# A change to a kernel

A Trainium2 kernel in Tile for eight cores. Each change is traced through the code before it is run; then its result is given, and at the end why.

## The inputs

From the reference program:

~~~python
kernel_name = 'mk_prb_d1_jaxref_r4_aa847f'
_drawn_inputs = setup_float32
def setup_float32(seed: int=0):
    np.random.seed(seed)
    _w = jnp.asarray
    def _L0_attn_setup():
        import jax, jax.numpy as jnp
        import numpy as np
        import math
        THETA = 500.0
        SCALE = 1.0
        NUM_HEADS = 16
        def apply_rope(t, theta=THETA, scale=SCALE):
            D = t.shape[-1]
            L = t.shape[-2]
            half = D // 2
            freqs = 1.0 / theta ** (jnp.arange(half, dtype=jnp.float32) / half)
            angles = scale * jnp.arange(L, dtype=jnp.float32)[:, None] * freqs[None, :]
            cos = jnp.cos(angles)
            sin = jnp.sin(angles)
            t1, t2 = (t[..., :half], t[..., half:])
            return jnp.concatenate([t1 * cos - t2 * sin, t1 * sin + t2 * cos], axis=-1)
        key = jax.random.key(0)
        k1, k2, k3 = jax.random.split(key, 3)
        B, L, Dm = (2, 1024, 256)
        x = jax.random.normal(k1, (B, L, Dm), dtype=jnp.float32)
        w_qkv = jax.random.normal(k2, (Dm, 3 * Dm), dtype=jnp.float32) * (1.0 / math.sqrt(Dm))
        b_qkv = jnp.zeros((3 * Dm,), dtype=jnp.float32)
        w_out = jax.random.normal(k3, (Dm, Dm), dtype=jnp.float32) * (1.0 / math.sqrt(Dm))
        b_out = jnp.zeros((Dm,), dtype=jnp.float32)
        return {'x': x, 'w_qkv': w_qkv, 'b_qkv': b_qkv, 'w_out': w_out, 'b_out': b_out}
    _L0_attn_in = _L0_attn_setup()
    def _L0_ffn_setup():
        import jax, jax.numpy as jnp
        import numpy as np
        B, S, D, T = (4, 1024, 256, 8)
        key = jax.random.key(0)
        k1, k2, k3, k4 = jax.random.split(key, 4)
        x = jax.random.normal(k1, (B, S, D), dtype=jnp.float32)
        tile_sigs = jax.random.normal(k2, (T, D), dtype=jnp.float32)
        bound = 1.0 / np.sqrt(D)
        W = jax.random.uniform(k3, (T, D, D), minval=-bound, maxval=bound, dtype=jnp.float32)
        b = jax.random.uniform(k4, (T, D), minval=-bound, maxval=bound, dtype=jnp.float32)
        return {'x': x, 'tile_sigs': tile_sigs, 'W': W, 'b': b}
    _L0_ffn_in = _L0_ffn_setup()
    _d = {'L0_attn_x': _L0_attn_in['x'], 'L0_attn_w_qkv': _L0_attn_in['w_qkv'], 'L0_attn_b_qkv': _L0_attn_in['b_qkv'], 'L0_attn_w_out': _L0_attn_in['w_out'], 'L0_attn_b_out': _L0_attn_in['b_out'], 'L0_ffn_tile_sigs': _L0_ffn_in['tile_sigs'], 'L0_ffn_W': _L0_ffn_in['W'], 'L0_ffn_b': _L0_ffn_in['b']}
    _x0 = _d['L0_attn_x']
    _d['L0_attn_x'] = jax.random.normal(jax.random.fold_in(jax.random.key(0), 1), (2, 2048, 256), dtype=_x0.dtype)
    del _x0
    return _d
def setup_float32(seed=0):
    import zlib
    import numpy as np
    out = dict(_drawn_inputs(seed))
    spreads = {'L0_attn_b_qkv': (0.0, 0.1), 'L0_attn_b_out': (0.0, 0.1)}
    factors = {}
    for name, (base, spread) in spreads.items():
        noise = np.random.default_rng([zlib.crc32(name.encode()), seed]).standard_normal(out[name].shape)
        drawn = base * np.exp(spread * noise) if base else spread * noise
        out[name] = jnp.asarray(drawn.astype(out[name].dtype))
    for name, factor in factors.items():
        out[name] = (out[name] * factor).astype(out[name].dtype)
    return out
def setup_inputs():
    return {k: jnp.asarray(v).astype(jnp.bfloat16) for k, v in setup_float32(0).items()}
~~~

## The kernel

This version passes the check below.

~~~python
import numpy as np
import ml_dtypes
from contextlib import ExitStack
import concourse.bass as bass
import concourse.tile as tile
from concourse import mybir
from concourse.replica_groups import get_cc_xor_peer_info
dt = mybir.dt
A = mybir.AluOpType
AF = mybir.ActivationFunctionType
BF = dt.bfloat16
F32 = dt.float32
PSUM = bass.MemoryType.PSUM
ET = mybir.EngineType
L = 2048
D = 256
H = 16
NCH = 4
QB = 256
SAFE = 57600.0
BLK = ((0, 256), (256, 128), (384, 128))
NB = len(BLK)
def input_shard_spec():
    return {"L0_attn_x": ("core_a", None, None)}
def _rope_table():
    half = 8
    freqs = (1.0 / np.float32(500.0) ** (np.arange(half, dtype=np.float32) / np.float32(half))).astype(np.float32)
    ang = (np.arange(L, dtype=np.float32)[:, None] * freqs[None, :]).astype(np.float32)
    cos, sin = np.cos(ang), np.sin(ang)
    i = np.arange(128) % 8
    blk = (np.arange(128) % 32) // 8
    tab = np.empty((NCH, 128, 512), np.float32)
    for g in range(NCH):
        tok = np.concatenate([g * 512 + 4 * np.arange(128) + j for j in range(4)])
        c, s = cos[tok].T[i], sin[tok].T[i]
        b = blk[:, None]
        tab[g] = np.where(b < 2, c, np.where(b == 2, s, -s))
    return tab.astype(ml_dtypes.bfloat16)
def _rope_sum():
    m = np.zeros((128, 128), np.float32)
    for s in range(4):
        for i in range(8):
            for ob, ibs in ((0, (0, 3)), (1, (1, 2)), (2, (1, 2)), (3, (0, 3))):
                for ib in ibs:
                    m[32 * s + 8 * ib + i, 32 * s + 8 * ob + i] = 1.0
    return m.astype(ml_dtypes.bfloat16)
def kernel(tc, ins, outs):
    nc = tc.nc
    x = ins["L0_attn_x"][0]
    wqkv = ins["L0_attn_w_qkv"]
    bqkv = ins["L0_attn_b_qkv"]
    wout = ins["L0_attn_w_out"]
    bout = ins["L0_attn_b_out"]
    sigs = ins["L0_ffn_tile_sigs"]
    W = ins["L0_ffn_W"]
    fb = ins["L0_ffn_b"]
    out = outs[0]
    tk_d = nc.inline_tensor(_rope_table(), name="ropetab")
    cm = np.zeros((128, 416), np.float32)
    cm[:, 0:128] = np.eye(128)
    cm = cm.astype(ml_dtypes.bfloat16)
    even = (np.arange(128) // 32) % 2 == 0
    cm[:, 128:256] = _rope_sum() * even
    cm[:, 256:384] = _rope_sum() * ~even
    cm[:, 384:416] = (np.arange(128)[:, None] // 32) == (np.arange(32)[None, :] % 4)
    cm_d = nc.inline_tensor(cm, name="cmats")
    im = np.zeros((128, 16), np.float32)
    im[:, 0:8] = np.arange(8)
    im[:, 8] = np.arange(128) % 32 >= 16
    im[:, 10] = 1e-5
    for h in range(4):
        im[:, 12 + h] = np.arange(128) // 32 == h
    iota_d = nc.inline_tensor(im, name="iota8")
    with ExitStack() as es:
        cp = es.enter_context(tc.tile_pool(name="const", bufs=1))
        wk = es.enter_context(tc.tile_pool(name="work", bufs=2))
        pp = es.enter_context(tc.tile_pool(name="pbuf", bufs=7))
        ps = es.enter_context(tc.tile_pool(name="ps", bufs=2, space=PSUM))
        pa = es.enter_context(tc.tile_pool(name="pa", bufs=2, space=PSUM))
        pacc = es.enter_context(tc.tile_pool(name="pacc", bufs=1, space=PSUM))
        def aux(shape=(128, 512), dtype=F32):
            return pa.tile(list(shape), dtype, name="aux", tag="aux")
        es.enter_context(tc.manual_schedule(engines={ET.PE, ET.DVE, ET.Pool, ET.Activation}))
        pid = nc.sync.partition_id()
        xs = [cp.tile([128, 4, D], BF, name=f"xs{g}") for g in range(NCH)]
        tk = [cp.tile([128, 512], BF, name=f"tk{g}") for g in range(NCH)]
        chunk = [(pid + g) % 4 for g in range(NCH)]
        def load_x(g):
            nc.sync.dma_start(out=xs[g][:], in_=x[bass.ds(chunk[g] * 512, 512), :].rearrange("(p j) d -> p j d", j=4))
        def load_tk(g):
            nc.sync.dma_start(out=tk[g][:], in_=tk_d[bass.ds(chunk[g], 1), :, :][0])
        cmt = cp.tile([128, 416], BF, name="cmt")
        ident = cmt[:, 0:128]
        rsum = [cmt[:, 128:256], cmt[:, 256:384]]
        bones = cmt[:, 384:416]
        wq_s = cp.tile([128, 2, 768], BF, name="wq_s")
        bq1 = cp.tile([1, 768], BF, name="bq1")
        im_s = cp.tile([128, 16], F32, name="im_s")
        iota = im_s[:, 0:8]
        load_x(0)
        nc.scalar.dma_start(out=wq_s[:, :, 0:512], in_=wqkv[:, 0:512].rearrange("(c p) n -> p c n", p=128))
        nc.scalar.dma_start(out=bq1[:], in_=bqkv[:].unsqueeze(0))
        nc.scalar.dma_start(out=im_s[:], in_=iota_d[:, :])
        nc.scalar.dma_start(out=cmt[:], in_=cm_d[:, :])
        load_tk(0)
        nc.sync.dma_start(out=wq_s[:, :, 512:768], in_=wqkv[:, 512:768].rearrange("(c p) n -> p c n", p=128))
        warm = cp.tile([128, 512], BF, name="warm")
        nc.vector.memset(warm[:], 1.0)
        ones = cp.tile([128, 128], BF, name="ones_s")
        nc.vector.memset(ones[:], 1.0)
        mhalf = cp.tile([128, 4], F32, name="mhalf")
        nc.gpsimd.memset(mhalf[:], -0.5)
        for g in range(1, NCH):
            load_x(g)
            load_tk(g)
        sg_s = cp.tile([8, D], BF, name="sg_s")
        nc.sync.dma_start(out=sg_s[:], in_=sigs[:, :])
        wo = cp.tile([128, 2, D], BF, name="wo")
        nc.sync.dma_start(out=wo[:], in_=wout[:, :].rearrange("(c p) n -> p c n", p=128))
        w2 = cp.tile([128, 2, 8, D], BF, name="w2")
        for c in range(2):
            nc.sync.dma_start(out=w2[:, c], in_=W[:, c * 128:(c + 1) * 128, :].rearrange("t p e -> p t e"))
        fb9 = cp.tile([128, D], BF, name="fb9")
        ohx = cp.tile([128, 4, 128], BF, name="ohx")
        ohT = cp.tile([128, 4, 128], BF, name="ohT")
        bo1 = cp.tile([1, D], BF, name="bo1")
        vt = [cp.tile([128, 4, H, 32], BF, name=f"vt{g}") for g in range(NCH)]
        kT = [cp.tile([128, 4, 512], BF, name=f"kT{g}") for g in range(NCH)]
        qza = cp.tile([128, 4, 2, 512], BF, name="qza")
        xnT = [cp.tile([128, 2, 512], BF, name=f"xnT{g}") for g in range(NCH)]
        mv0 = cp.tile([128, 4, 2], F32, name="mv0")
        bcol = cp.tile([128, 8], F32, name="bcol")
        wE = cp.tile([128, 2, 2, H, 2, 16], BF, name="wE")
        bE = cp.tile([1, 2, H, 2, 16], BF, name="bE")
        def dup_view(t, off):
            return t[:, off:off + 256].rearrange("p (h i) -> p h i", h=H).unsqueeze(2).to_broadcast([t.shape[0], H, 2, 16])
        for w in range(2):
            nc.gpsimd.tensor_copy(bE[:, w], dup_view(bq1, 256 * w))
        wEf = wE[:].rearrange("p c w h a i -> p c w (h a i)")
        bEf = bE[:].rearrange("p w h a i -> p w (h a i)")
        xnb = [cp.tile([128, 4, D], BF, name=f"xnb{g}") for g in range(NCH)]
        def ln_stats(g, js, mv):
            st = wk.tile([128, 4, 6], F32, name="st")
            for j in js:
                nc.vector.bn_stats(st[:, j], xs[g][:, j])
            for j in js:
                nc.vector.bn_aggr(mv[:, j], st[:, j])
        def ln_pool(g, js, mv):
            a, b = js[0], js[-1] + 1
            n = b - a
            ve = wk.tile([128, 4], F32, name="ve")
            nc.gpsimd.tensor_scalar(ve[:, 0:n], mv[:, a:b, 1], 1.0, 1e-5, A.mult, A.add)
            rstd = wk.tile([128, 4], F32, name="rstd")
            nc.gpsimd.tensor_tensor(rstd[:, 0:n], ve[:, 0:n], mhalf[:, 0:n], A.pow)
            nm = wk.tile([128, 4], F32, name="nm")
            nc.gpsimd.tensor_tensor(nm[:, 0:n], mv[:, a:b, 0], rstd[:, 0:n], A.mult)
            nc.gpsimd.tensor_scalar(nm[:, 0:n], nm[:, 0:n], -1.0, 0.0, A.mult, A.add)
            for i, j in enumerate(js):
                nc.gpsimd.tensor_scalar(xnb[g][:, j], xs[g][:, j], rstd[:, i:i + 1], nm[:, i:i + 1], A.mult, A.add)
        mvg = {g: cp.tile([128, 4, 2], F32, name=f"mvg{g}") for g in range(1, NCH)}
        def ln_steps(g):
            out = [lambda j=j: ln_stats(g, (j,), mvg[g]) for j in range(4)]
            out.append(lambda: (ln_pool(g, range(4), mvg[g]), vones(g)))
            return out
        def transp(dst, src, js):
            n = len(js)
            tp = aux((128, 2, n, 128), BF)
            for c in range(2):
                for i, j in enumerate(js):
                    nc.tensor.transpose(tp[:, c, i], src[:, j, c * 128:(c + 1) * 128], ident)
            nc.vector.tensor_copy(dst[:, :, js[0] * 128:(js[-1] + 1) * 128], tp[:].rearrange("p c j t -> p c (j t)"))
        def proj_k(g, c, t0=0, t1=512):
            kp = aux((128, t1 - t0))
            for dc in range(2):
                nc.tensor.matmul(kp[:], wEf[:, dc, 1, 128 * c:128 * (c + 1)], xnT[g][:, dc, t0:t1], start=dc == 0, stop=dc == 1)
            nc.vector.scalar_tensor_tensor(kT[g][:, c, t0:t1], kp[:], bcol[:, 4 + c:5 + c], tk[g][:, t0:t1], A.add, A.mult)
        qub = {}
        def proj_q(c, b):
            t0, t1 = b * QB, (b + 1) * QB
            qp = aux((128, QB))
            for dc in range(2):
                nc.tensor.matmul(qp[:], wEf[:, dc, 0, 128 * c:128 * (c + 1)], xnT[0][:, dc, t0:t1], start=dc == 0, stop=dc == 1)
            qub[c, b] = cp.tile([128, QB], BF, name=f"qu{c}_{b}")
            nc.vector.scalar_tensor_tensor(qub[c, b][:], qp[:], bcol[:, c:c + 1], tk[0][:, t0:t1], A.add, A.mult)
        def rope_q(c, b, fast=False):
            t0, t1 = b * QB, (b + 1) * QB
            q2 = aux((128, 2, QB))
            for u in range(2):
                nc.tensor.matmul(q2[:, u], rsum[u], qub[c, b][:], start=True, stop=True)
            if fast:
                nc.vector.tensor_copy(qza[:, c, 0, t0:t1], q2[:, 0])
                nc.scalar.copy(qza[:, c, 1, t0:t1], q2[:, 1])
            else:
                nc.vector.tensor_copy(qza[:, c, :, t0:t1], q2[:])
        def proj_v(g, jp):
            vp = aux((128, 2, 256))
            for jj in range(2):
                j = 2 * jp + jj
                for dc in range(2):
                    nc.tensor.matmul(vp[:, jj], xnT[g][:, dc, j * 128:(j + 1) * 128], wq_s[:, dc, 512:768], start=dc == 0, stop=dc == 1)
            (nc.scalar.copy if g == 0 else nc.vector.tensor_copy)(vt[g][:, 2 * jp:2 * jp + 2, :, 0:16], vp[:].rearrange("p j (h i) -> p j h i", h=H))
        def vones(g):
            nc.gpsimd.memset(vt[g][:, :, :, 16:32], 1.0)
        def bias_cols():
            bp = aux((128, 8))
            for w in range(2):
                for c in range(4):
                    nc.tensor.matmul(bp[:, 4 * w + c:4 * w + c + 1], bEf[:, w, 128 * c:128 * (c + 1)], ones[0:1, 0:1], start=True, stop=True)
            nc.vector.tensor_copy(bcol[:], bp[:])
        base = cp.tile([128, 4, D], F32, name="base")
        oh = cp.tile([128, 4, 8], F32, name="oh")
        sT = cp.tile([128, 2, 8], BF, name="sT")
        xT = cp.tile([128, 2, 512], BF, name="xT")
        nmean = cp.tile([128, 4], F32, name="nmean")
        ssum = cp.tile([128, 8], F32, name="ssum")
        sgn = cp.tile([8, D], BF, name="sgn")
        sgl = cp.tile([8, D], BF, name="sgl")
        def ffn_init():
            nc.gpsimd.memset(fb9[:], 0.0)
            nc.gpsimd.memset(ohx[:], 0.0)
            nc.gpsimd.memset(ohx[:, :, 0:1], 1.0)
            nc.sync.dma_start(out=fb9[1:9, :], in_=fb[:, :])
            nc.sync.dma_start(out=bo1[:], in_=bout[:].unsqueeze(0))
            nc.vector.tensor_scalar(sgn[:], sg_s[:], 0.0, None, A.is_gt)
            nc.vector.tensor_scalar(sgl[:], sg_s[:], 0.0, None, A.is_lt)
            nc.vector.tensor_tensor(sgn[:], sgn[:], sgl[:], A.subtract)
        def ffn_sign():
            sp = aux((128, 2, 8), BF)
            for c in range(2):
                nc.tensor.transpose(sp[:, c], sgn[:, c * 128:(c + 1) * 128], ident[0:8, 0:8])
            nc.vector.tensor_copy(sT[:], sp[:])
        scr = cp.tile([128, 4, 8], F32, name="scr")
        m8 = cp.tile([128, 4, 8], F32, name="m8")
        i8 = cp.tile([128, 4, 8], dt.uint32, name="i8")
        fi = cp.tile([128, 4], F32, name="fi")
        def route_a():
            rp = aux((128, 5, 8))
            for c in range(2):
                nc.tensor.matmul(rp[:, 4], ones[:], sT[:, c], start=c == 0, stop=c == 1)
            for j in range(4):
                for c in range(2):
                    nc.tensor.matmul(rp[:, j], xT[:, c, j * 128:(j + 1) * 128], sT[:, c], start=c == 0, stop=c == 1)
            nc.vector.tensor_copy(ssum[:], rp[:, 4])
            nc.vector.tensor_scalar(nmean[:], mv0[:, :, 0], -1.0, None, A.mult)
            for j in range(4):
                nc.vector.scalar_tensor_tensor(scr[:, j], ssum[:], nmean[:, j:j + 1], rp[:, j], A.mult, A.add)
        def route_b():
            for j in range(4):
                nc.vector.max_with_indices(m8[:, j], i8[:, j], scr[:, j])
        def route_c():
            nc.vector.tensor_copy(fi[:], i8[:, :, 0])
            for j in range(4):
                nc.vector.tensor_scalar(oh[:, j], iota, fi[:, j:j + 1], None, A.is_equal)
            nc.vector.tensor_copy(ohx[:, :, 1:9], oh[:])
        def ffn_oht():
            op = aux((128, 4, 128), BF)
            for j in range(4):
                nc.tensor.transpose(op[:, j], ohx[:, j], ident)
            nc.vector.tensor_copy(ohT[:], op[:])
        def ffn_part(j, q):
            yp = aux((128, 2, 256))
            for dc in range(2):
                nc.tensor.matmul(yp[:], xnT[0][:, dc, j * 128:(j + 1) * 128], w2[:, dc, 2 * q:2 * q + 2], start=dc == 0, stop=dc == 1)
            for u in range(2):
                t = 2 * q + u
                prev = xs[0][:, j] if t == 0 else base[:, j]
                nc.vector.scalar_tensor_tensor(base[:, j], yp[:, u], oh[:, j, t:t + 1], prev, A.mult, A.add)
        bvc = cp.tile([128, 2], BF, name="bvc")
        def out_bias_a():
            bvp = aux((128, 2))
            for c in range(2):
                nc.tensor.matmul(bvp[:, c:c + 1], bq1[:, 512 + 128 * c:640 + 128 * c], ones[0:1, 0:1], start=True, stop=True)
            nc.vector.tensor_copy(bvc[:], bvp[:])
        def out_bias_b():
            bop = aux((1, 256))
            for c in range(2):
                nc.tensor.matmul(bop[:], bvc[:, c:c + 1], wo[:, c], start=c == 0, stop=c == 1)
            nc.vector.tensor_tensor(fb9[0:1, :], bop[:], bo1[:], A.add)
        def tiles_of(qn, jp):
            return (2 * jp, 2 * jp + 1) if qn == 256 else (0, 1, 2, 3)
        def attn_unit(b, g, c, jp, sp):
            q0, qn = BLK[b]
            sc = ps.tile([128, 1024], F32, name="slot", tag="slot")
            for t, j in enumerate(tiles_of(qn, jp)):
                for r in range(2):
                    nc.tensor.matmul(
                        sc[:, r * 512 + t * qn:r * 512 + (t + 1) * qn],
                        kT[g][64 * r:64 * r + 64, c, j * 128:(j + 1) * 128],
                        qza[64 * r:64 * r + 64, c, sp, q0:q0 + qn],
                        start=True, stop=True, tile_position=(64 * r, 0))
            p = pp.tile([128, 1024], BF, name="pexp")
            nc.scalar.activation(p[:], sc[:], AF.Exp, scale=0.25)
            return p
        def attn_pv(acc, p2, b, g, c, jp):
            qn = BLK[b][1]
            for t, j in enumerate(tiles_of(qn, jp)):
                for s in range(4):
                    u = s // 2
                    nc.tensor.matmul(
                        acc[32 * s:32 * s + 32, c * qn:(c + 1) * qn],
                        vt[g][:, j, 4 * c + s],
                        p2[s % 2][:, u * 512 + t * qn:u * 512 + (t + 1) * qn],
                        start=(g == 0 and j == 0 and c * qn % 512 == 0),
                        stop=(g == NCH - 1 and j == 3),
                        tile_position=(0, 32 * s), skip_group_check=True)
        oN = {}
        aSb = {}
        def grab(acc, b, c):
            qn = BLK[b][1]
            aSb[b, c] = cp.tile([128, qn], BF, name=f"aS{b}_{c}")
            nc.vector.tensor_copy(aSb[b, c][:], acc[:, c * qn:(c + 1) * qn])
        def norm_c(b, *cs):
            nh = BLK[b][1] // 128
            n = len(cs)
            tp = aux((128, n, nh, 128), BF)
            for i, c in enumerate(cs):
                for h in range(nh):
                    nc.tensor.transpose(tp[:, i, h], aSb[b, c][:, h * 128:(h + 1) * 128], ident)
            rl = wk.tile([128, n, nh, 4], F32, name="rl")
            if cs[0] == 0:
                oN[b] = cp.tile([128, nh, 4, 4, 16], BF, name=f"oN{b}")
            tv = tp[:].rearrange("p n h (s e) -> p (n h s) e", s=4)
            rv_ = rl[:].rearrange("p n h s -> p (n h s)")
            nc.vector.reciprocal(rv_, tv[:, :, 16])
            for i, c in enumerate(cs):
                nc.vector.tensor_tensor(oN[b][:, :, c], tp[:, i].rearrange("p h (s e) -> p h s e", s=4)[:, :, :, 0:16],
                                        rl[:, i].unsqueeze(3).to_broadcast([128, nh, 4, 16]), A.mult)
        oT = {}
        def back_t(b, *ccs):
            nh = BLK[b][1] // 128
            n = len(ccs)
            tp = aux((128, n, nh, 128), BF)
            for i, cc in enumerate(ccs):
                for h in range(nh):
                    nc.tensor.transpose(tp[:, i, h], oN[b][:, h, 2 * cc:2 * cc + 2].rearrange("p c s i -> p (c s i)"), ident)
            if ccs[0] == 0:
                oT[b] = cp.tile([128, 2, nh, 128], BF, name=f"oT{b}")
            nc.vector.tensor_copy(oT[b][:, ccs[0]:ccs[-1] + 1], tp[:])
        res = [cp.tile([128, qn // 128, D], BF, name=f"res{b}") for b, (q0, qn) in enumerate(BLK)]
        recv = [cp.tile([128, 8, qn // 128 * D], BF, name=f"recv{b}") for b, (q0, qn) in enumerate(BLK)]
        ov = out.rearrange("b l d -> (b l) d").rearrange("(r p j) d -> p r j d", r=8, j=4)
        opt = {}
        def out_pre(b, last=False):
            t0, nh = BLK[b][0] // 128, BLK[b][1] // 128
            if last:
                o2 = ps.tile([128, 1024], F32, name="slot", tag="slot")
                opt[b] = [o2[:, 0:256]]
            else:
                o2 = aux((128, nh, 256))
                opt[b] = [o2[:, t] for t in range(nh)]
            for t in range(nh):
                nc.tensor.matmul(opt[b][t], ohT[:, t0 + t], fb9[:], start=True, stop=False)
                for cc in range(2):
                    nc.tensor.matmul(opt[b][t], fbT[b][:, cc, t], wo[:, cc], start=False, stop=False)
                nc.tensor.matmul(opt[b][t], oT[b][:, 0, t], wo[:, 0], start=False, stop=False)
                if not last:
                    nc.tensor.matmul(opt[b][t], oT[b][:, 1, t], wo[:, 1], start=False, stop=True)
        def out_fin(b, last=False):
            t0, nh = BLK[b][0] // 128, BLK[b][1] // 128
            if last:
                nc.tensor.matmul(opt[b][0], oT[b][:, 1, 0], wo[:, 1], start=False, stop=True)
            for t in range(nh):
                nc.vector.tensor_tensor(res[b][:, t], opt[b][t], base[:, t0 + t], A.add)
        fbT = [cp.tile([128, 2, qn // 128, 128], BF, name=f"fbT{b}") for b, (q0, qn) in enumerate(BLK)]
        sq = [cp.tile([128, 4, 512], BF, name=f"sq{g}") for g in range(NCH + 1)]
        nrm = cp.tile([128, NCH + 1], F32, name="nrm")
        kmx = cp.tile([128, 1], F32, name="kmx")
        okc = cp.tile([128, 1], BF, name="okc")
        cnt = cp.tile([1, 1], dt.int32, name="cnt")
        def square_k(g):
            for c in range(4):
                nc.gpsimd.tensor_tensor(sq[g][:, c], kT[g][:, c], kT[g][:, c], A.mult)
        def square_q(b):
            for c in range(4):
                nc.gpsimd.tensor_tensor(sq[NCH][:, c, b * QB:(b + 1) * QB], qub[c, b][:], qub[c, b][:], A.mult)
        def bound(i):
            bp = aux()
            for c in range(4):
                nc.tensor.matmul(bp[32 * c:32 * c + 32, :], bones, sq[i][:, c], start=True, stop=True,
                                 tile_position=(0, 32 * c), skip_group_check=True)
            nc.vector.reduce_max(nrm[:, i:i + 1], bp[:], axis=mybir.AxisListType.X)
        def bound_ok():
            nc.vector.reduce_max(kmx[:], nrm[:, 0:NCH], axis=mybir.AxisListType.X)
            nc.vector.tensor_scalar(okc[:], nrm[:, NCH:NCH + 1], kmx[:], SAFE, A.mult, A.is_le)
        def bound_count():
            fp = aux((1, 1))
            nc.tensor.matmul(fp[:], okc[:], ones[:, 0:1], start=True, stop=True)
            nc.vector.tensor_copy(cnt[:], fp[:])
        def true_max_path(live_p, live_acc):
            fbN = cp.tile([128, 4, 16, 16], BF, name="fbN")
            ks = cp.tile([128, 4, 512], BF, name="ks")
            vs = cp.tile([128, 16, 32], BF, name="vs")
            qs = cp.tile([128, 128], BF, name="qs")
            pT = cp.tile([128, 16, 128], BF, name="pT")
            m2 = cp.tile([128, 4], F32, name="m2")
            with tc.For_i(0, 4) as c:
                with tc.For_i(0, 4) as hs:
                    with tc.For_i(0, 4) as i:
                        for g in range(NCH):
                            nc.scalar.copy(ks[:, g], kT[g][:, bass.ds(c, 1), :][:, 0])
                            nc.vector.tensor_copy(vs[:, 4 * g:4 * g + 4], vt[g][:, :, bass.ds(c * 4 + hs, 1), :][:, :, 0])
                        nc.vector.tensor_tensor(qs[:], qza[:, bass.ds(c, 1), 0, bass.ds(i * 128, 128)][:, 0],
                                                qza[:, bass.ds(c, 1), 1, bass.ds(i * 128, 128)][:, 0], A.add)
                        nc.vector.tensor_scalar(qs[:], qs[:], im_s[:, bass.ds(hs + 12, 1)], None, A.mult)
                        sl = [ps.tile([128, 1024], F32, name="slot", tag="slot") for _ in range(2)]
                        for g in range(NCH):
                            nc.tensor.matmul(sl[g // 2][:, (g % 2) * 512:(g % 2 + 1) * 512], qs[:], ks[:, g], start=True, stop=True)
                        for k in range(2):
                            nc.vector.reduce_max(m2[:, k:k + 1], sl[k][:], axis=mybir.AxisListType.X)
                        nc.vector.reduce_max(m2[:, 2:3], m2[:, 0:2], axis=mybir.AxisListType.X)
                        nc.vector.tensor_scalar(m2[:, 3:4], m2[:, 2:3], -0.25, None, A.mult)
                        for k in range(2):
                            pe = wk.tile([128, 8, 128], BF, name="pe")
                            nc.scalar.activation(pe[:].rearrange("p k t -> p (k t)"), sl[k][:], AF.Exp, bias=m2[:, 3:4], scale=0.25)
                            tp = aux((128, 8, 128), BF)
                            for t in range(8):
                                nc.tensor.transpose(tp[:, t], pe[:, t], ident)
                            nc.vector.tensor_copy(pT[:, 8 * k:8 * k + 8], tp[:])
                        ov_ = aux((128, 32))
                        for t in range(16):
                            nc.tensor.matmul(ov_[:], pT[:, t], vs[:, t], start=t == 0, stop=t == 15)
                        rl = wk.tile([128, 1], F32, name="rlf")
                        nc.vector.reciprocal(rl[:], ov_[:, 16:17])
                        nc.vector.tensor_scalar(fbN[:, bass.ds(i, 1), bass.ds(c * 4 + hs, 1), :][:, 0, 0], ov_[:, 0:16], rl[:], None, A.mult)
            for b, (q0, qn) in enumerate(BLK):
                nh = qn // 128
                tp = aux((128, 2, nh, 128), BF)
                for cc in range(2):
                    for h in range(nh):
                        nc.tensor.transpose(tp[:, cc, h], fbN[:, q0 // 128 + h, 8 * cc:8 * cc + 8].rearrange("p a i -> p (a i)"), ident)
                nc.vector.tensor_copy(fbT[b][:], tp[:])
            nc.vector.memset(qza[:], 0.0)
            for c in range(4):
                nc.vector.tensor_scalar(aSb[0, c][:], warm[:, 0:256], im_s[:, 8:9], None, A.mult)
            for g in range(NCH):
                nc.vector.memset(vt[g][:, :, :, 0:16], 0.0)
            for p in live_p:
                nc.vector.memset(p[:], 1.0)
            nc.vector.tensor_scalar(live_acc, warm[:], im_s[:, 8:9], None, A.mult)
        def send(b):
            t0, nh = BLK[b][0] // 128, BLK[b][1] // 128
            with tc.collective(replica_groups=[list(range(8))], shared_outs=[recv[b][:]], sems=1, stream=f"s{b}") as cc:
                for arm in tc.SwitchCoreId([ET.Pool, ET.SP]):
                    rank = arm.logical % 8
                    node = arm.node_id_4
                    if rank:
                        peer = get_cc_xor_peer_info(arm.logical, rank, node_id_4=node)
                        cc.remote_dma(recv[b][:, rank], res[b][:].rearrange("p t d -> p (t d)"), remote_sem=cc.sems[0],
                                      pid=peer.peer_pid, routing_id=peer.peer_routing_id, dma_engine_mask=peer.peer_dma_mask)
                    else:
                        cc.wait_entry_barrier(synchronizes=[])
                        nc.sync.dma_start(out=ov[:, 0, t0:t0 + nh, :], in_=res[b][:])
                        tot = 0
                        for r in range(1, 8):
                            tot += bin(get_cc_xor_peer_info(arm.logical + r, r, node_id_4=node).peer_dma_mask).count("1")
                        cc.wait_inc(cc.sems[0], tot, acquire=[recv[b][:]])
                        nc.sync.dma_start(out=ov[:, 1:8, t0:t0 + nh, :],
                                          in_=recv[b][:, 1:8].rearrange("p r (t d) -> p r t d", t=nh))
        def warm_up(n):
            wp = aux()
            for _ in range(n):
                nc.tensor.matmul(wp[:], warm[:, 0:128], warm[:], start=True, stop=True)
        sd2 = wk.tile([128, 4], F32, name="sd2")
        nc.scalar.activation(sd2[:, 0:1], warm[:, 0:1], AF.Sqrt)
        warm_up(13)
        for dc in range(2):
            nc.vector.tensor_copy(wE[:, dc, 0], dup_view(wq_s[:, dc], 0))
            nc.scalar.copy(wE[:, dc, 1], dup_view(wq_s[:, dc], 256))
        ln_stats(0, (0, 1), mv0)
        sd = wk.tile([128, 4], F32, name="sd")
        rs0 = wk.tile([128, 4], F32, name="rs0")
        nc.scalar.activation(sd[:, 0:2], mv0[:, 0:2, 1], AF.Sqrt, bias=im_s[:, 10:11])
        ln_stats(0, (2,), mv0)
        def norm0(js):
            nc.vector.reciprocal(rs0[:, js[0]:js[-1] + 1], sd[:, js[0]:js[-1] + 1])
            for j in js:
                nc.vector.tensor_scalar(xnb[0][:, j], xs[0][:, j], mv0[:, j, 0:1], rs0[:, j:j + 1], A.subtract, A.mult)
        norm0((0, 1))
        ln_stats(0, (3,), mv0)
        nc.scalar.activation(sd[:, 2:4], mv0[:, 2:4, 1], AF.Sqrt, bias=im_s[:, 10:11])
        nc.scalar.activation(sd2[:, 2:3], warm[:, 0:1], AF.Exp)
        bias_cols()
        warm_up(2)
        transp(xnT[0], xnb[0], (0, 1))
        ln_stats(1, (0,), mvg[1])
        warm_up(2)
        proj_q(0, 0)
        proj_k(0, 0, 0, 256)
        rope_q(0, 0, True)
        warm_up(1)
        norm0((2, 3))
        vones(0)
        steps = []
        steps.append(lambda: transp(xnT[0], xnb[0], (2, 3)))
        steps.append(lambda: proj_k(0, 0, 256, 512))
        steps.append(lambda: proj_q(1, 0))
        steps.append(lambda: proj_k(0, 1, 0, 256))
        steps.append(lambda: rope_q(1, 0))
        steps.append(lambda: proj_v(0, 0))
        steps.append(lambda: proj_k(0, 1, 256, 512))
        steps.append(lambda: proj_q(2, 0))
        steps.append(lambda: (proj_v(0, 1), rope_q(2, 0)))
        steps.append(lambda: proj_k(0, 2))
        steps.append(lambda: proj_q(3, 0))
        steps.append(lambda: (rope_q(3, 0), proj_k(0, 3)))
        doubles = [(b, g, c, jp) for b in range(NB) for g in range(NCH) for c in range(4) for jp in range(BLK[b][1] // 128)]
        pend = []
        acc = {}
        def acc_of(b):
            if b == 0:
                if 0 not in acc:
                    acc[0] = pacc.tile([128, 1024], F32, name="acc")
                return acc[0]
            if 1 not in acc:
                acc[1] = pacc.tile([128, 1024], F32, name="acc")
            return acc[1][:, 512 * (b - 1):512 * b]
        def retire(item):
            p2, dd = item
            b, g, c, jp = dd
            attn_pv(acc_of(b), p2, *dd)
            if g == NCH - 1 and tiles_of(BLK[b][1], jp)[-1] == 3:
                return lambda: grab(acc_of(b), b, c)
            return None
        units = [(n, sp) for n in range(len(doubles)) for sp in range(2)]
        sched = {}
        def at(u, *fs):
            sched.setdefault(u, []).extend(fs)
        for i in range(16):
            for _ in range((1, 3, 2, 2)[i] if i < 4 else 1):
                if steps:
                    at(i, steps.pop(0))
        at(0, ln_steps(1)[1])
        at(1, ln_steps(1)[2])
        at(3, *ln_steps(1)[3:])
        for g, us in ((2, (12, 14, 16, 18, 18)), (3, (26, 28, 30, 32, 32))):
            for u, f in zip(us, ln_steps(g)):
                at(u, f)
        for g, us in ((1, (11, 13, 15, 21, 25, 17, 19)), (2, (23, 27, 33, 37, 41, 31, 35)), (3, (39, 43, 47, 51, 53, 45, 49))):
            at(us[0], lambda g=g: transp(xnT[g], xnb[g], range(4)))
            for c in range(4):
                at(us[1 + c], lambda g=g, c=c: proj_k(g, c))
            for jp in range(2):
                at(us[5 + jp], lambda g=g, jp=jp: proj_v(g, jp))
        at(20, ffn_init)
        at(29, lambda: transp(xT, xs[0], range(4)))
        at(32, ffn_sign)
        at(34, route_a)
        at(38, route_b)
        at(40, route_c)
        at(42, ffn_oht)
        at(55, lambda: proj_q(0, 1))
        for cn in range(4):
            at(57 + 2 * cn, lambda c=cn: rope_q(c, 1), (lambda c=cn: proj_q(c + 1, 1)) if cn < 3 else out_bias_a)
        at(64, out_bias_b)
        at(68, bound_count)
        def ffn_at(j, us):
            for q, u in enumerate(us):
                at(u, lambda q=q: ffn_part(j, q))
        ffn_at(0, (65, 67, 69, 71))
        ffn_at(1, (73, 81, 83, 85))
        ffn_at(2, (91, 93, 95, 99))
        ffn_at(3, (107, 109, 111, 113))
        at(75, lambda: norm_c(0, 0, 1))
        at(77, lambda: norm_c(0, 2, 3))
        at(79, lambda: back_t(0, 0, 1))
        at(87, lambda: out_pre(0))
        at(89, lambda: (out_fin(0), send(0)))
        at(97, lambda: norm_c(1, 0, 1))
        at(101, lambda: norm_c(1, 2, 3))
        at(103, lambda: back_t(1, 0, 1))
        at(105, lambda: (out_pre(1), out_fin(1), send(1)))
        at(125, lambda: norm_c(2, 0))
        at(127, lambda: norm_c(2, 1))
        at(19, lambda: square_k(0))
        at(33, lambda: square_k(1))
        at(42, lambda: square_k(2))
        at(43, lambda: square_q(0))
        at(54, lambda: square_k(3))
        at(61, lambda: square_q(1))
        at(36, lambda: bound(0))
        at(44, lambda: bound(1))
        at(54, lambda: bound(2))
        at(64, lambda: bound(3))
        at(66, lambda: bound(4), bound_ok)
        at(0, lambda: [nc.gpsimd.memset(t[:], 0.0) for t in fbT])
        def keep_warm():
            wp = aux()
            nc.tensor.matmul(wp[:], warm[:, 0:128], warm[:], start=True, stop=True)
        cur = None
        for un, (n, sp) in enumerate(units):
            dd = doubles[n]
            b, g, c, jp = dd
            p = attn_unit(b, g, c, jp, sp)
            fin = None
            if sp == 0:
                cur = p
                if len(pend) > 1:
                    fin = retire(pend.pop(0))
            else:
                pend.append(((cur, p), dd))
            if fin:
                fin()
            for f in sched.get(un, ()):
                f()
            if sp == 1 and un not in sched and un - 1 not in sched:
                keep_warm()
            if un == 73:
                rv = nc.values_load(cnt[0:1, 0:1], min_val=0, max_val=128)
                with tc.If(rv < 128, preferred_fallthrough_block=False):
                    true_max_path([t for pr, _ in pend for t in pr], acc_of(1))
        retire(pend.pop(0))()
        back_t(2, 0)
        out_pre(2, True)
        norm_c(2, 2)
        retire(pend.pop(0))()
        norm_c(2, 3)
        back_t(2, 1)
        out_fin(2, True)
        send(2)
~~~

## The check

Each version is built for the chip and then run in the instruction-level simulator with its race detector on. The run must end, and the outputs must be finite and agree with the reference within bounds. A version can fail by a data race, a semaphore race, a deadlock, NaN or inf, wrong values, a read of memory that it has not written, or a refusal by the build. The simulator fills memory that was never written with NaN and refuses most reads of bytes that still belong to an earlier tile. Tile gives a tile its slot at its first write; tiles of one tag take their slots in the order in which the code first writes them, while other ready work may be reordered; a deadlock over slots is found when the kernel is built.

## Change 1, to the kernel above

~~~diff
--- before.py
+++ after.py
@@ -97,7 +97,9 @@
         bq1 = cp.tile([1, 768], BF, name="bq1")
         im_s = cp.tile([128, 16], F32, name="im_s")
         iota = im_s[:, 0:8]
-        load_x(0)
+        for hx in range(2):
+            nc.sync.dma_start(out=xs[0][:, 2 * hx:2 * hx + 2],
+                              in_=x[bass.ds(chunk[0] * 512, 512), :].rearrange("(p j) d -> p j d", j=4)[:, 2 * hx:2 * hx + 2])
         nc.scalar.dma_start(out=wq_s[:, :, 0:512], in_=wqkv[:, 0:512].rearrange("(c p) n -> p c n", p=128))
         nc.scalar.dma_start(out=bq1[:], in_=bqkv[:].unsqueeze(0))
         nc.scalar.dma_start(out=im_s[:], in_=iota_d[:, :])
@@ -482,27 +484,13 @@
         bias_cols()
         warm_up(2)
         transp(xnT[0], xnb[0], (0, 1))
-        ln_stats(1, (0,), mvg[1])
         warm_up(2)
+        norm0((2, 3))
         proj_q(0, 0)
         proj_k(0, 0, 0, 256)
+        transp(xnT[0], xnb[0], (2, 3))
         rope_q(0, 0, True)
-        warm_up(1)
-        norm0((2, 3))
         vones(0)
-        steps = []
-        steps.append(lambda: transp(xnT[0], xnb[0], (2, 3)))
-        steps.append(lambda: proj_k(0, 0, 256, 512))
-        steps.append(lambda: proj_q(1, 0))
-        steps.append(lambda: proj_k(0, 1, 0, 256))
-        steps.append(lambda: rope_q(1, 0))
-        steps.append(lambda: proj_v(0, 0))
-        steps.append(lambda: proj_k(0, 1, 256, 512))
-        steps.append(lambda: proj_q(2, 0))
-        steps.append(lambda: (proj_v(0, 1), rope_q(2, 0)))
-        steps.append(lambda: proj_k(0, 2))
-        steps.append(lambda: proj_q(3, 0))
-        steps.append(lambda: (rope_q(3, 0), proj_k(0, 3)))
         doubles = [(b, g, c, jp) for b in range(NB) for g in range(NCH) for c in range(4) for jp in range(BLK[b][1] // 128)]
         pend = []
         acc = {}
@@ -525,13 +513,17 @@
         sched = {}
         def at(u, *fs):
             sched.setdefault(u, []).extend(fs)
-        for i in range(16):
-            for _ in range((1, 3, 2, 2)[i] if i < 4 else 1):
-                if steps:
-                    at(i, steps.pop(0))
-        at(0, ln_steps(1)[1])
-        at(1, ln_steps(1)[2])
-        at(3, *ln_steps(1)[3:])
+        bn = ln_steps(1)
+        at(0, lambda: proj_k(0, 0, 256, 512), lambda: proj_q(1, 0))
+        at(1, lambda: proj_k(0, 1, 0, 256), lambda: rope_q(1, 0, True), bn[0])
+        at(2, lambda: proj_v(0, 0), bn[1])
+        at(3, lambda: proj_k(0, 1, 256, 512), bn[2])
+        at(4, lambda: proj_q(2, 0), bn[3], bn[4])
+        at(5, lambda: proj_k(0, 2))
+        at(6, lambda: rope_q(2, 0), lambda: proj_v(0, 1))
+        at(7, lambda: proj_q(3, 0))
+        at(8, lambda: rope_q(3, 0))
+        at(9, lambda: proj_k(0, 3))
         for g, us in ((2, (12, 14, 16, 18, 18)), (3, (26, 28, 30, 32, 32))):
             for u, f in zip(us, ln_steps(g)):
                 at(u, f)
@@ -556,19 +548,20 @@
         def ffn_at(j, us):
             for q, u in enumerate(us):
                 at(u, lambda q=q: ffn_part(j, q))
-        ffn_at(0, (65, 67, 69, 71))
-        ffn_at(1, (73, 81, 83, 85))
-        ffn_at(2, (91, 93, 95, 99))
-        ffn_at(3, (107, 109, 111, 113))
-        at(75, lambda: norm_c(0, 0, 1))
-        at(77, lambda: norm_c(0, 2, 3))
-        at(79, lambda: back_t(0, 0, 1))
-        at(87, lambda: out_pre(0))
-        at(89, lambda: (out_fin(0), send(0)))
-        at(97, lambda: norm_c(1, 0, 1))
-        at(101, lambda: norm_c(1, 2, 3))
-        at(103, lambda: back_t(1, 0, 1))
-        at(105, lambda: (out_pre(1), out_fin(1), send(1)))
+        ffn_at(0, (65, 67, 69, 75))
+        at(77, lambda: norm_c(0, 0, 1))
+        at(79, lambda: norm_c(0, 2, 3))
+        at(81, lambda: back_t(0, 0, 1))
+        ffn_at(1, (83, 85, 87, 89))
+        at(91, lambda: out_pre(0))
+        at(93, lambda: (out_fin(0), send(0)))
+        ffn_at(2, (95, 97, 99, 101))
+        at(103, lambda: norm_c(1, 0, 1))
+        at(105, lambda: norm_c(1, 2, 3))
+        at(107, lambda: back_t(1, 0, 1))
+        at(109, lambda: out_pre(1))
+        at(111, lambda: (out_fin(1), send(1)))
+        ffn_at(3, (113, 115, 117, 119))
         at(125, lambda: norm_c(2, 0))
         at(127, lambda: norm_c(2, 1))
         at(19, lambda: square_k(0))
~~~

### Trace

1. The diff, hunk by hunk.
 - Hunk 1: `load_x(0)` becomes two DMAs on the sync queue into `xs[0][:, 0:2]` and `xs[0][:, 2:4]`.
 - Hunk 2: prologue. `ln_stats(1, (0,), mvg[1])`, one `warm_up(1)` and the `steps` list go. `norm0((2, 3))` and `transp(xnT[0], xnb[0], (2, 3))` move ahead of `rope_q(0, 0, True)`. Touches tag `aux`, `xnb[0]`, `xnT[0]`.
 - Hunk 3: explicit `at(0..9, ...)` placement of `proj_k`, `proj_q`, `rope_q`, `proj_v` and the `bn` steps. Touches `kT[0]`, `qub`, `qza`, `vt[0]`, `mvg[1]`.
 - Hunk 4: units of `ffn_part`, `norm_c`, `back_t`, `out_pre`, `out_fin` and `send` for blocks 0 and 1. Touches `base`, `oN`, `oT`, `res`, `recv`, `aux`.

2. Hunk 1: do the two halves cover `xs[0]`? hx=0 gives j 0:2 and hx=1 gives j 2:4, with both sides shaped [128, 2, 256]. Dim 0 remains the partition and the last dim stays contiguous. The first readers `ln_stats(0, (0, 1), mv0)` and `ln_stats(0, (2,), mv0)` lie later in program order, so Tile's tracking supplies the waits. Covered.

3. Hunk 2, inputs of the moved `norm0((2, 3))`: it reads `sd[:, 2:4]`, written by the second `AF.Sqrt` activation, which stands above `bias_cols()`. It also reads `mv0[:, 2:4]`, from `ln_stats(0, (2,), mv0)` and `ln_stats(0, (3,), mv0)`, both above. It writes `xnb[0][:, 2:4]`, which the moved `transp(..., (2, 3))` reads after it. In order.

4. Hunk 2, `aux` slots (two) with engines in program order: `warm_up(2)`, `qp`, `kp`, `tp`, `q2`. Could PE wait on a DVE instruction placed behind something that needs PE later? The `tp` transposes need the slot of `qp`, freed by proj_q's `scalar_tensor_tensor`. On DVE that follows only `norm0((2, 3))`, which needs ACT and earlier DVE results. `q2` then needs the slot of `kp`, freed in the same way. No cycle forms.

5. Hunk 3, statistics of chunk 1: `bn = ln_steps(1)` has five entries: four stats and the (ln_pool, vones) pair. bn[0] is at unit 1, bn[1] at 2, bn[2] at 3, bn[3] and bn[4] at 4. All four j of `mvg[1]` are written before `ln_pool` reads `mv[:, a:b, 1]`. `transp(xnT[1], xnb[1], ...)` stays at 11. The removed `ln_stats` is replaced.

6. Hunk 3, score operands. Unit = 2n + sp; block 0, g=0 has n=0..7 with (c, jp) = (0,0), (0,1), (1,0), and so on.
 - Units 0-1: kT c0 0:256 and qza c0, from the prologue.
 - Unit 2: kT c0 256:512, from unit 0.
 - Unit 4: kT c1 0:256 and qza c1, from unit 1, with `proj_q(1, 0)` in unit 0.
 - Unit 6: kT c1 256:512, from unit 3.
 - Unit 8: c2, from `proj_k(0, 2)` at 5 and `rope_q(2, 0)` at 6, whose `qub` comes from unit 4.
 - Unit 12: c3, from units 7, 8 and 9.
 Every score operand precedes its read.

7. Hunk 3, `rope_q(1, 0, True)`: DVE and ACT each copy half of one PSUM bank. Both read tile `q2`, and Tile serialises two engines on one bank of a tensor. The ACT copy sits behind exp of unit 1, whose matmuls are already ahead on PE. It cannot block.

8. Hunk 3, values: is `vt[0]` complete before each `attn_pv`? The loop body runs `attn_unit`, then `fin = retire(pend.pop(0))` if `sp == 0` and `len(pend) > 1`, then `for f in sched.get(un, ()): f()`. By hand:
 - unit 1: pend = [0].
 - unit 2: length 1, no retire; afterwards `proj_v(0, 0)` writes `vt[0][:, 0:2, :, 0:16]`.
 - unit 3: pend = [0, 1].
 - unit 4: length 2, double 0 (c0, jp0) retires and reads j 0 and 1: written at unit 2, good.
 - unit 5: pend = [1, 2].
 - unit 6: double 1 = (0, 0, 0, 1) retires. `tiles_of(256, 1)` is (2, 3), so the stationary operand is `vt[g][:, j, 4 * c + s]` = `vt[0][:, 2, 0..3]` and then `vt[0][:, 3, 0..3]`.
 The writer of `vt[0][:, 2:4, :, 0:16]` is `proj_v(0, 1)`, and the diff puts it in `at(6, lambda: rope_q(2, 0), lambda: proj_v(0, 1))`. That list runs after the retire of the same unit.

9. Does any other line write those bytes earlier? `vones(0)` writes only `16:32`. The memset of `0:16` in `true_max_path` is under unit 73's `tc.If`. The pool is `const` with bufs=1, and `vt0` is a name of its own. Before the change, step 9 of the list, `(proj_v(0, 1), rope_q(2, 0))`, landed at i=4 (counts 1, 3, 2, 2, 1), ahead of unit 6. In the new code nothing writes them first.

10. Could scheduling swap the two? PE is under `manual_schedule`, so the attn_pv matmuls precede the proj_v matmuls on PE. Dependencies follow program order, so ACT's copy into `vt[0]` becomes a write after that read and is ordered behind it. No race arises: the read always meets bytes never written. Those hold NaN, which the matmul would carry into `acc[0]` columns 0:256, then `aSb[0, 0]`, `oN[0]` and the output of block 0.

11. Hunk 4, `base` and `res`. Rows j=0 are done at 75 and j=1 at 89, before `out_fin(0)` at 93. j=2 is done at 101, before 111; j=3 at 119, before the tail. The last grab of block 0 (n=31) is at unit 66, before `norm_c(0, 0, 1)` at 77; that of block 1 (n=47) is at 98, before 103 and 105. These hold.

12. Hunk 4, `aux` held across units: `out_pre(0)` at 91 to `out_fin(0)` at 93, and 109 to 111. Units 92 and 110 have sp=0 and no schedule entry, so no `keep_warm` intervenes. Unit 73 now has no entry, so `keep_warm` runs there before the `If`; it is an ordinary aux tile whose matmul needs only `warm`.

13. Weighing: the only fault is at unit 6, and it is certain on every schedule: PE reads `vt[0][:, 2:4, :, 0:16]` before `proj_v(0, 1)` has produced it. The read of unwritten memory comes first and NaN follows from it, so the first failure is forecast as the read itself, with NaN in the result as the alternative label.

Verdict before the run: it reads memory that it has not written, or goes out of bounds (chance of passing: 3 in 100).

### Result

The version read memory that it had not written, or went out of bounds.

~~~text
concourse.bass_interp.WorkerFailure: Worker process crashed during simulation: 1 (exit code 1), 2 (exit code 1), 3 (exit code 1), 4 (exit code 1), 5 (exit code 1), 6 (exit code 1), 7 (exit code 1), 8 (exit code 1)
Worker 1 raised RuntimeError: Attempt to read data for sbuf tensor vt0_159 (id: 28) accessed memory that's partially uninitialized
(The other workers' errors are in this exception's `raised`, and on stderr.)
~~~

## Trying a fix

Steps 8 to 10 found this: the message's partially uninitialized `vt0_159` is `vt[0]`, whose 2:4 slice is unwritten when double 1 retires in unit 6. `proj_v(0, 1)` has to precede that retire; the end of unit 5 supplies this and leaves `rope_q(2, 0)` at 6.

~~~diff
--- before.py
+++ after.py
@@ -520,6 +520,6 @@
         at(3, lambda: proj_k(0, 1, 256, 512), bn[2])
         at(4, lambda: proj_q(2, 0), bn[3], bn[4])
-        at(5, lambda: proj_k(0, 2))
-        at(6, lambda: rope_q(2, 0), lambda: proj_v(0, 1))
+        at(5, lambda: proj_k(0, 2), lambda: proj_v(0, 1))
+        at(6, lambda: rope_q(2, 0))
         at(7, lambda: proj_q(3, 0))
         at(8, lambda: rope_q(3, 0))
~~~

The scalar copy into `vt[0][:, 2:4, :, 0:16]` now precedes the matmuls of double 1 in program order, so Tile makes them wait for it. Its inputs, `xnT[0]` and `wq_s`, are ready. The new risk is the order of the two `aux` slots and of the copy behind unit 5's exp; neither needs later PE work, so no cycle forms. A later fault hidden by the first remains possible, but the operands of the other units check out. Chance of passing: 91 in 100.

The patched version passed the check.

The pass confirms that `proj_v(0, 1)` in unit 5 cures the fault in the simulator; the patched version was not run on a chip, and no run tested a hunk alone. The cause's "2:4 slice is unwritten" is too wide: `vones(0)` had filled columns `16:32`, so only `0:16` were missing. The change stands whole, except that unit 5 now carries both `proj_k(0, 2)` and `proj_v(0, 1)`.

## Why change 1 failed

Rule, from the code: an operand must be written before its read in program order, and the loop body runs `retire(pend.pop(0))` before `for f in sched.get(un, ()): f()`. A producer needed by a retire must therefore stand in an earlier unit. In the first kernel the ninth entry of `steps` ran `proj_v(0, 1)` at unit 4.

A chip would be harmed too: by the code, PE would multiply leftover SBUF bytes as V, giving wrong results for block 0 (not run).

The trace in hindsight. Step 8 decided it, by running `pend` by hand; step 9 ruled out another writer and step 10 a reordering. Recounted, the retires at units 4, 6, 66 and 98 hold. The result settles that the read itself is reported before any NaN reaches an output, the doubt left in step 13. The patched version's pass agrees with steps 2 to 7, 11 and 12 as far as the simulator goes. Step 3 miscounts in passing: the `AF.Sqrt` activation into `sd[:, 2:4]` is the third in the code and the second into `sd`; the order it claims holds. No step rested on unseen lines.

To carry over. When work is re-spread over the slots of a software pipeline, compute for each producer the first slot in which its consumer is issued, and check whether the loop body issues the consumer before or after that slot's scheduled functions; the same slot number is too late where the consumer comes first.
